# A change to a kernel

A Trainium2 kernel in Tile for eight cores. Each change is traced through the code before it is run; then its result is given, and at the end why.

## The inputs

From the reference program:

~~~python
kernel_name = 'mk_decoder_preln_d1_seqx_r4_519144'
~~~

The reference program's inputs, by name, type and shape, before any split over the cores:

~~~text
x: bfloat16 [4, 1024, 256]
ctx_768: bfloat16 [4, 77, 192]
L0_attn_wq: bfloat16 [256, 256]
L0_attn_wk: bfloat16 [256, 256]
L0_attn_wv: bfloat16 [256, 256]
L0_attn_wo: bfloat16 [256, 256]
L0_xattn_Wq: bfloat16 [256, 1024]
L0_xattn_Wk: bfloat16 [192, 1024]
L0_xattn_Wv: bfloat16 [192, 1024]
L0_xattn_Wo: bfloat16 [1024, 256]
L0_xattn_bo: bfloat16 [256]
L0_ffn_Wr: bfloat16 [256, 8]
L0_ffn_br: bfloat16 [8]
L0_ffn_W1: bfloat16 [8, 256, 1024]
L0_ffn_b1: bfloat16 [8, 1024]
L0_ffn_W2: bfloat16 [8, 1024, 256]
L0_ffn_b2: bfloat16 [8, 256]
~~~

## The kernel

This version passes the check below. Lines that stand in the diff are not repeated here, as marked.

~~~python
import numpy as np
from concourse import bass, mybir
from concourse.masks import make_identity
A = mybir.ActivationFunctionType
O = mybir.AluOpType
X = mybir.AxisListType.X
F32 = mybir.dt.float32
BF = mybir.dt.bfloat16
U32 = mybir.dt.uint32
H = 16
F = 32
EPS = 1e-5
GUARD = 2e-6
def input_shard_spec():
    return {
        "x": (("core_a", "core_b"), None, None),
        "ctx_768": (("core_a", "core_b"), None, None),
    }
def kernel(tc, ins, outs):
    nc = tc.nc
    out = outs[0]
    x = ins["x"]
    groups = [list(range(8))]
    from contextlib import ExitStack
    with ExitStack() as es:
        cst = es.enter_context(tc.sbuf_pool(name="cst", bufs=1))
        ps = es.enter_context(tc.psum_pool(name="ps", bufs=1))
        def ps2(shape, dt, name):
# ... lines 29 to 50 stand in the diff
        Wv = cst.tile([96, 2, 1024], BF, name="Wv")
        nc.sync.dma_start(out=Wk[:], in_=ins["L0_xattn_Wk"][:, :].rearrange("(a p) c -> p a c", p=96))
        nc.sync.dma_start(out=Wv[:], in_=ins["L0_xattn_Wv"][:, :].rearrange("(a p) c -> p a c", p=96))
        Wq = cst.tile([128, 2, 1024], BF, name="Wq")
        nc.sync.dma_start(out=Wq[:], in_=ins["L0_xattn_Wq"][:, :].rearrange("(a p) c -> p a c", p=128))
        Wo = cst.tile([128, 8, 256], BF, name="Wo")
        nc.sync.dma_start(out=Wo[:], in_=ins["L0_xattn_Wo"][:, :].rearrange("(a p) c -> p a c", p=128))
        bo = cst.tile([1, 256], BF, name="bo")
        nc.sync.dma_start(out=bo[:], in_=ins["L0_xattn_bo"][None, :])
        Wr = cst.tile([128, 2, 8], BF, name="Wr")
# ... lines 61 to 69 stand in the diff
            nc.sync.dma_start(out=W1[:, e], in_=ins["L0_ffn_W1"][e].rearrange("(a p) f -> p a f", p=128))
# ... lines 71 to 102 stand in the diff
        rstd = cst.tile([128, 8], F32, name="rstd")
        nmr = cst.tile([128, 8], F32, name="nmr")
        xn = att.tile([128, 8, 256], BF, name="xn")
        xnT = att.tile([128, 2, 1024], BF, name="xnT")
        def ln_stats(src, t, stats, mv):
            nc.vector.bn_stats(stats[:, t, :], src)
            nc.vector.bn_aggr(mv[:, t, :], stats[:, t, :])
        def ln_finish(sl, mv, sd, rstd, nmr):
# ... lines 111 to 131 stand in the diff
                for t in range(4):
                    nc.tensor.transpose(pt[:, c, t * 128:(t + 1) * 128], xn[:, 4 * b + t, c * 128:(c + 1) * 128], ident[:])
            nc.vector.tensor_copy(xnT[:, 0, b * 512:(b + 1) * 512], pt[:, 0, :])
            nc.scalar.copy(xnT[:, 1, b * 512:(b + 1) * 512], pt[:, 1, :])
        def proj(b, w):
            p = ps2([128, 4, 256], F32, "pj")
            for t in range(4):
# ... lines 139 to 189 stand in the diff
                nc.tensor.transpose(pt[:, t * 128:(t + 1) * 128], qt[:, t, 4 * g:4 * g + 4, :].rearrange("p h f -> p (h f)"), ident[:])
            nc.vector.tensor_copy(qT[g][:], pt[:])
        def ktrans(g, b):
# ... lines 193 to 215 stand in the diff
                nc.tensor.transpose(pt[:, c, 0:77], ctx[:, c * 96:(c + 1) * 96], ident[0:77, 0:77])
            nc.vector.tensor_copy(ctxT[:], pt[:, :, 0:77])
            for hf in range(2):
                p = ps1([128, 4, 77], F32, "pt")
# ... lines 220 to 300 stand in the diff
        rs2 = cst.tile([128, 4], F32, name="rs2")
        nm2 = cst.tile([128, 4], F32, name="nm2")
# ... lines 303 to 323 stand in the diff
            p = ps2([128, 2, 512], F32, "pj")
            for i in range(2):
# ... lines 326 to 356 stand in the diff
        rs3 = cst.tile([128, 4], F32, name="rs3")
# ... lines 358 to 381 stand in the diff
        mine = cst.tile([1, 8], F32, name="mine")
        nc.vector.tensor_copy(mine[:], pr[:])
        every = cst.tile([1, 8, 8], F32, name="every")
        with tc.collective(replica_groups=groups, shared_outs=[every[:]], sems=1) as cc:
# ... lines 386 to 392 stand in the diff
        nc.vector.tensor_tensor(sc8[:], every[:, bass.ds(base, 1), :].rearrange("p a f -> p (a f)"), every[:, bass.ds(base + 1, 1), :].rearrange("p a f -> p (a f)"), O.add)
        sc9 = cst.tile([1, 8], F32, name="sc9")
        nc.vector.scalar_tensor_tensor(sc9[:], sc8[:], 1.0 / 1024.0, brf[:], O.mult, O.add)
        mx = cst.tile([1, 8], F32, name="mx")
        mi = cst.tile([1, 8], U32, name="mi")
        nc.vector.max(mx[:], sc9[:])
        nc.vector.max_index(mi[:], mx[:], sc9[:])
        ET = mybir.EngineType
        ex = nc.values_load(mi[0:1, 0:1], engines=(ET.PE, ET.Activation, ET.DVE), min_val=0, max_val=7)
        W1v = W1[:].rearrange("p e a f -> p (e a f)")
        W2v = W2[:].rearrange("p e a c -> p (e a c)")
        hT = late.tile([128, 8, 512], BF, name="hT")
        pf = []
        for f2 in range(4):
            p = ps2([128, 2, 512], F32, "pj")
            for i in range(2):
                f = 2 * f2 + i
                for c in range(2):
                    nc.tensor.matmul(p[:, i, :], W1v[:, bass.ds(ex * 2048 + (c * 1024 + f * 128), 128)], x3T[:, c, :], start=(c == 0), stop=(c == 1))
                bias = b1f[:, bass.ds(ex * 8 + f, 1)]
                if i:
                    nc.scalar.activation(hT[:, f, :], p[:, i, :], A.Relu, bias=bias)
                else:
                    nc.vector.tensor_scalar(hT[:, f, :], p[:, i, :], bias, 0.0, O.add, O.max)
        py = ps2([128, 4, 256], F32, "pj")
        yo = late.tile([128, 4, 256], BF, name="yo")
        for t in range(4):
            nc.tensor.matmul(py[:, t, :], ones1[:], b2[:, bass.ds(ex * 256, 256)], start=True, stop=False)
            for f in range(8):
                nc.tensor.matmul(py[:, t, :], hT[:, f, t * 128:(t + 1) * 128], W2v[:, bass.ds(ex * 2048 + f * 256, 256)], start=False, stop=(f == 7))
            nc.vector.tensor_tensor(yo[:, t, :], py[:, t, :], h2[:, t, :], O.add)
        gat = late.tile([128, 8, 4, 256], BF, name="gat")
        ov = out[:, :, :].rearrange("b (h p t) c -> p (b h) t c", h=2, p=128)
        gv = gat[:].rearrange("p r t c -> p r (t c)")
        with tc.collective(replica_groups=groups, shared_outs=[gat[:]], sems=1) as cc:
            (recv,) = cc.sems
            inc = cc.remote_dma_broadcast_einops(gv, yo[:].rearrange("p t c -> p (t c)"), remote_sem=recv, repeat="R p f -> S p R f")
            cc.wait_inc(recv, inc, acquire=[gat[:]])
        nc.sync.dma_start(out=ov[:, 0:4], in_=gat[:, 0:4])
        nc.scalar.dma_start(out=ov[:, 4:8], in_=gat[:, 4:8])
~~~

## The check

Each version is built for the chip and then run in the instruction-level simulator with its race detector on. The run must end, and the outputs must be finite and agree with the reference within bounds. A version can fail by a data race, a semaphore race, a deadlock, NaN or inf, wrong values, a read of memory that it has not written, or a refusal by the build. The simulator fills memory that was never written with NaN and refuses most reads of bytes that still belong to an earlier tile. Tile gives a tile its slot at its first write; tiles of one tag take their slots in the order in which the code first writes them, while other ready work may be reordered; a deadlock over slots is found when the kernel is built.

## Change 1, to the kernel above

~~~diff
--- before.py
+++ after.py
@@ -29,22 +29,15 @@
             return ps.tile(shape, dt, name=name, tag="two", bufs=3)
         def ps1(shape, dt, name):
             return ps.tile(shape, dt, name=name, tag="one", bufs=2)
-        pid = nc.partition_id()
-        half = pid % 2
+        half = nc.sync.partition_id() % 2
+        half2 = nc.scalar.partition_id() % 2
         xt = cst.tile([128, 8, 256], BF, name="xt")
         xv = x[0]
         nc.sync.dma_start(out=xt[:, 0:4, :], in_=xv[bass.ds(half * 512, 512), :].rearrange("(p t) c -> p t c", p=128))
-        nc.scalar.dma_start(out=xt[:, 4:8, :], in_=xv[bass.ds(512 - half * 512, 512), :].rearrange("(p t) c -> p t c", p=128))
-        wraw = cst.tile([128, 3, 2, 256], BF, name="wraw")
-        for i, n in enumerate(("wq", "wk", "wv")):
-            nc.gpsimd.dma_start(out=wraw[:, i], in_=ins["L0_attn_" + n][:, :].rearrange("(a p) c -> p a c", p=128))
-        ident = cst.tile([128, 128], BF, name="ident")
-        make_identity(nc, ident[:])
-        mid = es.enter_context(tc.sbuf_pool(name="mid", bufs=1))
-        wop = mid.tile([128, 2, H, 32], BF, name="wop")
-        nc.gpsimd.memset(wop[:], 0.0)
-        for a in range(2):
-            nc.sync.dma_start(out=wop[:, a, :, 0:16], in_=ins["L0_attn_wo"][a * 128:(a + 1) * 128, :].rearrange("p (h d) -> p h d", h=H))
+        nc.scalar.dma_start(out=xt[:, 4:8, :], in_=xv[bass.ds(512 - half2 * 512, 512), :].rearrange("(p t) c -> p t c", p=128))
+        wraw = cst.tile([128, 4, 2, 256], BF, name="wraw")
+        for i, n in enumerate(("wq", "wk", "wv", "wo")):
+            nc.sync.dma_start(out=wraw[:, i], in_=ins["L0_attn_" + n][:, :].rearrange("(a p) c -> p a c", p=128))
         ctx = cst.tile([77, 192], BF, name="ctx")
         nc.sync.dma_start(out=ctx[:], in_=ins["ctx_768"][0])
         Wk = cst.tile([96, 2, 1024], BF, name="Wk")
@@ -61,9 +54,10 @@
         nc.sync.dma_start(out=Wr[:], in_=ins["L0_ffn_Wr"][:, :].rearrange("(a p) e -> p a e", p=128))
         br = cst.tile([1, 8], BF, name="br")
         nc.sync.dma_start(out=br[:], in_=ins["L0_ffn_br"][None, :])
-        b1 = cst.tile([128, 64], BF, name="b1")
-        with nc.allow_non_contiguous_dma("small bias load"):
-            nc.sync.dma_start(out=b1[:], in_=ins["L0_ffn_b1"][:, :].rearrange("e (f p) -> p (e f)", p=128))
+        b1r = cst.tile([64, 128], BF, name="b1r")
+        nc.sync.dma_start(out=b1r[:], in_=ins["L0_ffn_b1"][:, :].rearrange("e (f p) -> (e f) p", p=128))
+        b2 = cst.tile([1, 2048], BF, name="b2")
+        nc.sync.dma_start(out=b2[:], in_=ins["L0_ffn_b2"][:, :].rearrange("(o e) c -> o (e c)", o=1))
         W1 = cst.tile([128, 8, 2, 1024], BF, name="W1")
         W2 = cst.tile([128, 8, 8, 256], BF, name="W2")
         for e in range(8):
@@ -71,32 +65,26 @@
             nc.sync.dma_start(out=W2[:, e], in_=ins["L0_ffn_W2"][e].rearrange("(a p) c -> p a c", p=128))
         epst = cst.tile([128, 1], F32, name="epst")
         nc.vector.memset(epst[:], EPS)
-        ones1 = cst.tile([1, 128], BF, name="ones1")
-        nc.vector.memset(ones1[:], 1.0)
-        onesk = cst.tile([128, 64], BF, name="onesk")
-        nc.gpsimd.memset(onesk[:], 1.0)
-        nones = cst.tile([128, 32], BF, name="nones")
-        nc.gpsimd.memset(nones[:], -1.0)
-        onesf = cst.tile([128, 128], F32, name="onesf")
-        nc.gpsimd.memset(onesf[:], 1.0)
         gA = cst.tile([128, 1], F32, name="gA")
         nc.vector.memset(gA[:], -0.25 + GUARD)
         gD = cst.tile([128, 1], F32, name="gD")
         nc.vector.memset(gD[:], GUARD)
+        ones1 = cst.tile([1, 128], BF, name="ones1")
+        nc.vector.memset(ones1[:], 1.0)
+        ident = cst.tile([128, 128], BF, name="ident")
+        make_identity(nc, ident[:])
+        mid = es.enter_context(tc.sbuf_pool(name="mid", bufs=1))
+        Atok = mid.tile([128, 4, 256], BF, name="Atok")
+        AT = [mid.tile([128, 512], BF, name=f"AT{c}") for c in range(2)]
+        woT = mid.tile([128, 2, 256], BF, name="woT")
         es2 = es.enter_context(ExitStack())
         att = es2.enter_context(tc.sbuf_pool(name="att", bufs=1))
+        wk = es2.enter_context(tc.sbuf_pool(name="wk", bufs=1))
         qt = att.tile([128, 4, H, F], BF, name="qt")
         kt_ = att.tile([128, 8, H, F], BF, name="kt_")
-        nc.gpsimd.memset(qt[:], 0.0)
-        nc.gpsimd.memset(kt_[:], 0.0)
         Vn = att.tile([128, 8, H, F], BF, name="Vn")
-        nc.gpsimd.memset(Vn[:], 0.0)
-        V17 = att.tile([128, 8, H, 17], BF, name="V17")
-        nc.gpsimd.memset(V17[:, :, :, 16:17], 1.0)
-        mask = att.tile([128, 4, 32], BF, name="mask")
-        nc.gpsimd.memset(mask[:], 0.0)
-        for j in range(4):
-            nc.gpsimd.memset(mask[32 * j:32 * j + 32, j, :], 1.0)
+        nc.gpsimd.memset(qt[:, :, :, 23:32], 0.0)
+        nc.gpsimd.memset(qt[:, :, :, 22:23], 1.0)
         stats = cst.tile([128, 8, 6], F32, name="stats")
         mv = cst.tile([128, 8, 2], F32, name="mv")
         sd = cst.tile([128, 8], F32, name="sd")
@@ -111,21 +99,25 @@
             nc.scalar.activation(sd[:, sl], mv[:, sl, 1], A.Sqrt, bias=epst[:])
             nc.vector.reciprocal(rstd[:, sl], sd[:, sl])
             nc.vector.scalar_tensor_tensor(nmr[:, sl], mv[:, sl, 0], -1.0, rstd[:, sl], O.mult, O.mult)
-        for b in range(2):
+        def ln1(b):
             sl = slice(4 * b, 4 * b + 4)
             for t in range(4 * b, 4 * b + 4):
                 ln_stats(xt[:, t, :], t, stats, mv)
             ln_finish(sl, mv, sd, rstd, nmr)
             for t in range(4 * b, 4 * b + 4):
-                eng = nc.vector if t % 2 == 0 else nc.gpsimd
-                eng.tensor_scalar(xn[:, t, :], xt[:, t, :], rstd[:, t:t + 1], nmr[:, t:t + 1], O.mult, O.add)
+                i = t % 4
+                if i == 1:
+                    nc.scalar.activation(xn[:, t, :], xt[:, t, :], A.Identity, bias=nmr[:, t:t + 1], scale=rstd[:, t:t + 1])
+                else:
+                    eng = nc.gpsimd if i == 3 else nc.vector
+                    eng.tensor_scalar(xn[:, t, :], xt[:, t, :], rstd[:, t:t + 1], nmr[:, t:t + 1], O.mult, O.add)
         wT = att.tile([128, 2, 768], BF, name="wT")
-        for i in range(3):
+        def wtrans(i, dst):
             pt = ps1([128, 2, 256], BF, "pt")
             for c in range(2):
                 for a in range(2):
                     nc.tensor.transpose(pt[:, c, a * 128:(a + 1) * 128], wraw[:, i, a, c * 128:(c + 1) * 128], ident[:])
-            nc.scalar.copy(wT[:, :, i * 256:(i + 1) * 256], pt[:])
+            nc.scalar.copy(dst, pt[:])
         def xn_transpose(b):
             pt = ps1([128, 2, 512], BF, "pt")
             for c in range(2):
@@ -139,51 +131,41 @@
                 for c in range(2):
                     nc.tensor.matmul(p[:, t, :], xnT[:, c, (4 * b + t) * 128:(4 * b + t + 1) * 128], wT[:, c, w * 256:(w + 1) * 256], start=(c == 0), stop=(c == 1))
             return p
-        sqp = att
         def features(dst, p, isq, nmin):
             pv = p[:].rearrange("p t (h d) -> p t h d", h=H)
-            sq = sqp.tile([128, 64, 16], F32, name="sq", bufs=2)
+            sq = wk.tile([128, 64, 16], F32, name="sq", tag="yA", bufs=2)
             nc.scalar.activation(sq[:].rearrange("p a d -> p (a d)"), p[:].rearrange("p t c -> p (t c)"), A.Square)
-            n1 = sqp.tile([128, 4, H], F32, name="n1", bufs=2)
+            n1 = att.tile([128, 4, H], F32, name="n1", bufs=2)
             nc.vector.tensor_reduce(n1[:].rearrange("p t h -> p (t h)"), sq[:], X, O.add)
-            nc.vector.tensor_reduce(nmin, n1[:].rearrange("p t h -> p (t h)"), X, O.min)
-            nm = sqp.tile([128, 4, H], F32, name="nm", bufs=2)
+            nm = att.tile([128, 4, H], F32, name="nm", bufs=2)
             nc.vector.tensor_scalar(nm[:], n1[:], -1.0, None, O.add)
-            al = sqp.tile([128, 4, H], F32, name="al", bufs=2)
+            al = att.tile([128, 4, H], F32, name="al", bufs=2)
             nc.vector.reciprocal(al[:], nm[:])
             sc = al
             if isq:
-                sc = sqp.tile([128, 4, H], F32, name="al2", bufs=1)
+                sc = att.tile([128, 4, H], F32, name="al2", bufs=1)
                 nc.vector.tensor_scalar(sc[:], al[:], -2.0, None, O.mult)
             scb = sc[:].unsqueeze(3).to_broadcast([128, 4, H, 16])
             nc.vector.tensor_tensor(dst[:, :, :, 0:16], pv, scb, O.mult)
-            sq2 = sqp.tile([128, 64, 16], F32, name="sq", bufs=2)
+            sq2 = wk.tile([128, 64, 16], F32, name="sq", tag="yA", bufs=2)
             nc.scalar.activation(sq2[:].rearrange("p (t h) d -> p t h d", t=4), dst[:, :, :, 0:16], A.Square, scale=(0.5 if isq else 1.0))
-            n2 = sqp.tile([128, 4, H], F32, name="n2", bufs=2)
+            n2 = att.tile([128, 4, H], F32, name="n2", bufs=2)
             nc.vector.tensor_reduce(n2[:].rearrange("p t h -> p (t h)"), sq2[:], X, O.add)
-            f1 = sqp.tile([128, 4, H], F32, name="f1", bufs=2)
+            f1 = att.tile([128, 4, H], F32, name="f1", bufs=2)
             nc.vector.tensor_tensor(f1[:], n2[:], nm[:], O.mult)
             fo, ao = (16, 19) if isq else (19, 16)
             fh = dst[:, :, :, fo]
+            ah = dst[:, :, :, ao]
+            nc.gpsimd.tensor_copy(ah, al[:])
+            nc.gpsimd.tensor_copy(dst[:, :, :, ao + 1], ah)
+            nc.gpsimd.tensor_tensor(dst[:, :, :, ao + 2], al[:], ah, O.subtract)
             nc.vector.tensor_copy(fh, f1[:])
             nc.gpsimd.tensor_copy(dst[:, :, :, fo + 2], fh)
             nc.vector.tensor_tensor(dst[:, :, :, fo + 1], f1[:], fh, O.subtract)
-            ah = dst[:, :, :, ao]
-            nc.vector.tensor_copy(ah, al[:])
-            nc.gpsimd.tensor_copy(dst[:, :, :, ao + 1], ah)
-            nc.vector.tensor_tensor(dst[:, :, :, ao + 2], al[:], ah, O.subtract)
-            if not isq:
-                pass
-        nc.gpsimd.memset(qt[:, :, :, 22:23], 1.0)
-        nc.gpsimd.memset(kt_[:, :, :, 22:23], 0.5)
+            nc.vector.tensor_reduce(nmin, n1[:].rearrange("p t h -> p (t h)"), X, O.min)
         nmins = cst.tile([128, 4], F32, name="nmins")
         qT = [att.tile([128, 512], BF, name=f"qT{g}") for g in range(4)]
         kT = [att.tile([128, 1024], BF, name=f"kT{g}") for g in range(4)]
-        xn_transpose(0)
-        pq = proj(0, 0)
-        features(qt[:], pq, True, nmins[:, 0:1])
-        pk = proj(0, 1)
-        features(kt_[:, 0:4], pk, False, nmins[:, 1:2])
         def qtrans(g):
             pt = ps1([128, 512], BF, "pt")
             for t in range(4):
@@ -193,23 +175,49 @@
             pt = ps1([128, 512], BF, "pt")
             for t in range(4):
                 nc.tensor.transpose(pt[:, t * 128:(t + 1) * 128], kt_[:, 4 * b + t, 4 * g:4 * g + 4, :].rearrange("p h f -> p (h f)"), ident[:])
-            nc.scalar.copy(kT[g][:, b * 512:(b + 1) * 512], pt[:])
+            nc.vector.tensor_copy(kT[g][:, b * 512:(b + 1) * 512], pt[:])
         def vproj(b):
             pv = proj(b, 2)
             pvv = pv[:].rearrange("p t (h d) -> p t h d", h=H)
             nc.scalar.mul(Vn[:, 4 * b:4 * b + 4, :, 0:16], pvv, -1.0)
-            nc.vector.tensor_scalar(V17[:, 4 * b:4 * b + 4, :, 0:16], Vn[:, 4 * b:4 * b + 4, :, 0:16], -1.0, None, O.mult)
+        MU = att.tile([128, 4, 128], BF, name="MU")
+        mask = att.tile([128, 4, 32], BF, name="mask")
+        def mterm(g):
+            pm = ps1([128, 128], F32, "pt")
+            for k in range(8):
+                nc.tensor.matmul(pm[:], kt_[:, k, 4 * g:4 * g + 4, :].rearrange("p h f -> p (h f)"), Vn[:, k, 4 * g:4 * g + 4, :].rearrange("p h d -> p (h d)"), start=(k == 0), stop=(k == 7))
+            nc.vector.tensor_tensor(MU[:, g, :], pm[:], mask[:].rearrange("p j d -> p (j d)"), O.mult)
+        ln1(0)
+        nc.gpsimd.memset(kt_[:, :, :, 23:32], 0.0)
+        nc.gpsimd.memset(kt_[:, :, :, 22:23], 0.5)
+        nc.gpsimd.memset(Vn[:, :, :, 17:32], 0.0)
+        nc.gpsimd.memset(Vn[:, :, :, 16:17], -1.0)
+        nc.gpsimd.memset(mask[:], 0.0)
+        for j in range(4):
+            nc.gpsimd.memset(mask[32 * j:32 * j + 32, j, :], -1.0)
+        wtrans(0, wT[:, :, 0:256])
+        xn_transpose(0)
+        wtrans(1, wT[:, :, 256:512])
+        pq = proj(0, 0)
+        pk = proj(0, 1)
+        ln1(1)
+        features(qt[:], pq, True, nmins[:, 0:1])
+        xn_transpose(1)
+        features(kt_[:, 0:4], pk, False, nmins[:, 1:2])
         qtrans(0)
         ktrans(0, 0)
+        wtrans(2, wT[:, :, 512:768])
         vproj(0)
-        xn_transpose(1)
         pk = proj(1, 1)
         features(kt_[:, 4:8], pk, False, nmins[:, 2:3])
         vproj(1)
         ktrans(0, 1)
+        mterm(0)
         ctxT = cst.tile([96, 2, 77], BF, name="ctxT")
         KT = cst.tile([128, 8, 77], BF, name="KT")
-        VX = cst.tile([77, 1024], BF, name="VX")
+        VX = cst.tile([77, 16, 65], BF, name="VX")
+        b1f = cst.tile([128, 64], F32, name="b1f")
+        sel = cst.tile([8, 8, 77], BF, name="sel")
         def xkv():
             pt = ps1([96, 2, 78], BF, "pt")
             for c in range(2):
@@ -220,81 +228,107 @@
                 for i in range(4):
                     for c in range(2):
                         nc.tensor.matmul(p[:, i, :], Wk[:, c, (4 * hf + i) * 128:(4 * hf + i + 1) * 128], ctxT[:, c, :], start=(c == 0), stop=(c == 1))
-                nc.scalar.copy(KT[:, 4 * hf:4 * hf + 4, :], p[:])
+                nc.vector.tensor_copy(KT[:, 4 * hf:4 * hf + 4, :], p[:])
             for n in range(2):
-                p = ps1([77, 512], F32, "pt")
+                p = ps1([77, 8, 64], F32, "pt")
                 for c in range(2):
-                    nc.tensor.matmul(p[:], ctxT[:, c, :], Wv[:, c, n * 512:(n + 1) * 512], start=(c == 0), stop=(c == 1))
-                nc.vector.tensor_copy(VX[:, n * 512:(n + 1) * 512], p[:])
-        xkv()
-        woT = mid.tile([128, 4, 256], BF, name="woT")
-        for g in range(4):
-            pt = ps1([128, 256], BF, "pt")
-            for a in range(2):
-                nc.tensor.transpose(pt[:, a * 128:(a + 1) * 128], wop[:, a, 4 * g:4 * g + 4, :].rearrange("p h d -> p (h d)"), ident[:])
-            nc.scalar.copy(woT[:, g, :], pt[:])
-        MU = att.tile([128, 4, 4, 32], BF, name="MU")
-        MD = att.tile([128, 4, 4, 32], BF, name="MD")
-        nc.gpsimd.memset(MU[:], 0.0)
-        def mterm(g):
-            pm = ps1([128, 4, 17], F32, "pt")
-            for k in range(8):
-                nc.tensor.matmul(pm[:].rearrange("p j d -> p (j d)"), kt_[:, k, 4 * g:4 * g + 4, :].rearrange("p h f -> p (h f)"), V17[:, k, 4 * g:4 * g + 4, :].rearrange("p h d -> p (h d)"), start=(k == 0), stop=(k == 7))
-            nc.vector.tensor_tensor(MU[:, g, :, 0:16], pm[:, :, 0:16], mask[:, :, 0:16], O.mult)
-            nc.vector.tensor_tensor(MD[:, g], mask[:], pm[:, :, 16:17].to_broadcast([128, 4, 32]), O.mult)
-        for g in range(4):
-            if g:
-                qtrans(g)
-                ktrans(g, 0)
-                ktrans(g, 1)
-            mterm(g)
-        AT = [mid.tile([128, 512], BF, name=f"AT{g}") for g in range(4)]
-        wk = es2.enter_context(tc.sbuf_pool(name="wk", bufs=1))
-        NA = 18
-        unit = 0
-        for g in range(4):
-            U = ps1([128, 512], F32, "pt")
-            D = ps1([128, 512], F32, "pt")
-            nc.tensor.matmul(U[:], MU[:, g].rearrange("p j d -> p (j d)"), qT[g][:], start=True, stop=True)
-            nc.tensor.matmul(D[:], MD[:, g].rearrange("p j d -> p (j d)"), qT[g][:], start=True, stop=True)
-            for k in range(8):
-                S = wk.tile([128, 4, 512], BF, name="S", bufs=3)
-                for hp in range(2):
-                    sc = ps2([128, 2, 512], F32, "pj")
-                    for i in range(2):
-                        j = 2 * hp + i
-                        nc.tensor.matmul(sc[:, i, :], kT[g][32 * j:32 * j + 32, k * 128:(k + 1) * 128], qT[g][32 * j:32 * j + 32, :], start=True, stop=True)
-                    useA = (unit * NA) // 64 != ((unit + 1) * NA) // 64
-                    unit += 1
-                    sv = S[:, 2 * hp:2 * hp + 2, :]
-                    if useA:
-                        y = wk.tile([128, 2, 512], F32, name="yA", bufs=2)
-                        nc.scalar.activation(y[:], sc[:], A.Square)
-                        nc.scalar.activation(sv, y[:], A.Sqrt, bias=gA[:])
-                    else:
-                        c = wk.tile([128, 2, 512], BF, name="c", bufs=3)
-                        c1 = wk.tile([128, 2, 512], BF, name="c1", bufs=3)
-                        nc.vector.tensor_scalar(c[:], sc[:], -0.5, None, O.add)
-                        nc.vector.tensor_scalar(c1[:], c[:], 1.0, None, O.add)
-                        y = wk.tile([128, 2, 512], BF, name="yD", bufs=3)
-                        nc.vector.tensor_tensor(y[:], c[:], c1[:], O.mult)
-                        nc.scalar.activation(sv, y[:], A.Sqrt, bias=gD[:])
-                for j in range(4):
-                    nc.tensor.matmul(U[32 * j:32 * j + 32, :], Vn[:, k, 4 * g + j, :], S[:, j, :], start=False, stop=(k == 7), skip_group_check=True)
-                for j in range(4):
-                    nc.tensor.matmul(D[32 * j:32 * j + 32, :], nones[:], S[:, j, :], start=False, stop=(k == 7), skip_group_check=True)
-            rec = wk.tile([128, 512], F32, name="rec", bufs=2)
-            nc.vector.reciprocal(rec[:], D[:])
-            nc.vector.tensor_tensor(AT[g][:], U[:], rec[:], O.mult)
+                    nc.tensor.matmul(p[:].rearrange("p h d -> p (h d)"), ctxT[:, c, :], Wv[:, c, n * 512:(n + 1) * 512], start=(c == 0), stop=(c == 1))
+                nc.scalar.copy(VX[:, 8 * n:8 * n + 8, 0:64], p[:])
+            nc.gpsimd.memset(VX[:, :, 64:65], 1.0)
+            nc.gpsimd.tensor_copy(sel[:], ident[0:8, 0:8].unsqueeze(2).to_broadcast([8, 8, 77]))
+            nc.gpsimd.tensor_scalar(sel[:], sel[:], -1.0, None, O.mult)
+            pt = ps1([128, 64], BF, "pt")
+            nc.tensor.transpose(pt[:], b1r[:], ident[0:64, 0:64])
+            nc.vector.tensor_copy(b1f[:], pt[:])
+        steps = [(g, k) for g in range(4) for k in range(8)]
+        LAG = 3
+        NT1 = 18
+        Ucur = {}
+        def scores(s):
+            g, k = steps[s]
+            S = wk.tile([128, 4, 512], BF, name="S", bufs=LAG + 2)
+            t1 = (s * NT1) // 32 != ((s + 1) * NT1) // 32
+            scs = []
+            for hp in range(2):
+                sc = ps2([128, 2, 512], F32, "pj")
+                for i in range(2):
+                    j = 2 * hp + i
+                    nc.tensor.matmul(sc[:, i, :], kT[g][32 * j:32 * j + 32, k * 128:(k + 1) * 128], qT[g][32 * j:32 * j + 32, :], start=True, stop=True)
+                scs.append(sc)
+            c = wk.tile([128, 4, 512], BF, name="c", bufs=2)
+            c1 = wk.tile([128, 4, 512], BF, name="c1", bufs=2)
+            yd = wk.tile([128, 4, 512], BF, name="yD", bufs=2)
+            if t1:
+                y = wk.tile([128, 2, 512], F32, name="yA", bufs=2)
+                nc.scalar.activation(y[:], scs[0][:], A.Square)
+                nc.vector.tensor_scalar(c[:, 2:4, :], scs[1][:], -0.5, None, O.add)
+                nc.vector.tensor_scalar(c1[:, 2:4, :], c[:, 2:4, :], 1.0, None, O.add)
+                nc.gpsimd.tensor_tensor(yd[:, 2:4, :], c[:, 2:4, :], c1[:, 2:4, :], O.mult)
+                nc.scalar.activation(S[:, 0:2, :], y[:], A.Sqrt, bias=gA[:])
+                return lambda: nc.scalar.activation(S[:, 2:4, :], yd[:, 2:4, :], A.Sqrt, bias=gD[:]), S
+            nc.vector.tensor_scalar(c[:, 0:2, :], scs[0][:], -0.5, None, O.add)
+            nc.vector.tensor_scalar(c[:, 2:4, :], scs[1][:], -0.5, None, O.add)
+            nc.vector.tensor_scalar(c1[:], c[:], 1.0, None, O.add)
+            nc.gpsimd.tensor_tensor(yd[:, 2:4, :], c[:, 2:4, :], c1[:, 2:4, :], O.mult)
+            nc.vector.tensor_tensor(yd[:, 0:2, :], c[:, 0:2, :], c1[:, 0:2, :], O.mult)
+            return lambda: nc.scalar.activation(S[:], yd[:], A.Sqrt, bias=gD[:]), S
+        def finish(g):
+            U = Ucur.pop(g)
+            us = wk.tile([128, 512], BF, name="us", bufs=2)
+            nc.vector.tensor_copy(us[:], U[:])
+            pt = ps1([128, 4, 4, 32], BF, "pt")
+            for t in range(4):
+                nc.tensor.transpose(pt[:, t].rearrange("p j d -> p (j d)"), us[:, t * 128:(t + 1) * 128], ident[:])
+            rec = wk.tile([128, 4, 4], F32, name="rec", bufs=2)
+            nc.vector.reciprocal(rec[:], pt[:, :, :, 16])
+            nc.vector.tensor_tensor(Atok[:, :, 64 * g:64 * g + 64].rearrange("p t (j d) -> p t j d", j=4), pt[:, :, :, 0:16], rec[:].unsqueeze(3).to_broadcast([128, 4, 4, 16]), O.mult)
+            if g % 2:
+                c = g // 2
+                pt = ps1([128, 512], BF, "pt")
+                for t in range(4):
+                    nc.tensor.transpose(pt[:, t * 128:(t + 1) * 128], Atok[:, t, c * 128:(c + 1) * 128], ident[:])
+                nc.vector.tensor_copy(AT[c][:], pt[:])
+        def accum(s, S):
+            g, k = steps[s]
+            if k == 0:
+                Ucur[g] = ps1([128, 512], F32, "pt")
+                nc.tensor.matmul(Ucur[g][:], MU[:, g, :], qT[g][:], start=True, stop=True)
+            U = Ucur[g]
+            for j in range(4):
+                nc.tensor.matmul(U[32 * j:32 * j + 32, :], Vn[:, k, 4 * g + j, :], S[:, j, :], start=False, stop=(k == 7), skip_group_check=True)
+            if k == 7:
+                finish(g)
+        pend = []
+        late_sqrt = None
+        for s in range(32):
+            fn, S = scores(s)
+            if late_sqrt is not None:
+                late_sqrt()
+            late_sqrt = fn
+            pend.append((s, S))
+            g, k = steps[s]
+            if g < 3:
+                if k == 1:
+                    qtrans(g + 1)
+                if k == 2:
+                    ktrans(g + 1, 0)
+                if k == 3:
+                    ktrans(g + 1, 1)
+                if k == 4:
+                    mterm(g + 1)
+            if s == 6:
+                wtrans(3, woT[:])
+            if s == 14:
+                xkv()
+            if len(pend) > LAG:
+                accum(*pend.pop(0))
+        late_sqrt()
+        while pend:
+            accum(*pend.pop(0))
         es2.close()
         late = es.enter_context(tc.sbuf_pool(name="late", bufs=1, reuse_waits="tile"))
-        b2 = late.tile([1, 2048], BF, name="b2")
-        nc.sync.dma_start(out=b2[:], in_=ins["L0_ffn_b2"][:, :].rearrange("(o e) c -> o (e c)", o=1))
         h1 = late.tile([128, 4, 256], F32, name="h1")
         po = ps2([128, 4, 256], F32, "pj")
-        for t in range(4):
-            for g in range(4):
-                nc.tensor.matmul(po[:, t, :], AT[g][:, t * 128:(t + 1) * 128], woT[:, g, :], start=(g == 0), stop=(g == 3))
         st2 = cst.tile([128, 4, 6], F32, name="st2")
         mv2 = cst.tile([128, 4, 2], F32, name="mv2")
         sd2 = cst.tile([128, 4], F32, name="sd2")
@@ -303,21 +337,30 @@
         xn2 = late.tile([128, 4, 256], BF, name="xn2")
         x2T = late.tile([128, 2, 512], BF, name="x2T")
         for t in range(4):
+            for c in range(2):
+                nc.tensor.matmul(po[:, t, :], AT[c][:, t * 128:(t + 1) * 128], woT[:, c, :], start=(c == 0), stop=(c == 1))
             nc.vector.tensor_tensor(h1[:, t, :], po[:, t, :], xt[:, t, :], O.add)
             ln_stats(h1[:, t, :], t, st2, mv2)
         ln_finish(slice(0, 4), mv2, sd2, rs2, nm2)
-        def norm_T(h, rs, nm, xo, xT):
-            for t in range(4):
-                if t % 2:
+        dmy = cst.tile([128, 1], F32, name="dmy")
+        nc.scalar.activation(dmy[:], sd2[:, 0:1], A.Exp, scale=0.0)
+        def norm_T(h, rs, nm, xo, xT, acc=None):
+            for t in range(4):
+                if t == 1:
                     nc.scalar.activation(xo[:, t, :], h[:, t, :], A.Identity, bias=nm[:, t:t + 1], scale=rs[:, t:t + 1])
                 else:
-                    nc.vector.tensor_scalar(xo[:, t, :], h[:, t, :], rs[:, t:t + 1], nm[:, t:t + 1], O.mult, O.add)
+                    eng = nc.gpsimd if t == 3 else nc.vector
+                    eng.tensor_scalar(xo[:, t, :], h[:, t, :], rs[:, t:t + 1], nm[:, t:t + 1], O.mult, O.add)
             pt = ps1([128, 2, 512], BF, "pt")
-            for t in range(4):
+            for c in range(2):
+                for t in range(4):
+                    nc.tensor.transpose(pt[:, c, t * 128:(t + 1) * 128], xo[:, t, c * 128:(c + 1) * 128], ident[:])
+            if acc is None:
+                nc.vector.tensor_copy(xT[:, 0, :], pt[:, 0, :])
+                nc.scalar.copy(xT[:, 1, :], pt[:, 1, :])
+            else:
                 for c in range(2):
-                    nc.tensor.transpose(pt[:, c, t * 128:(t + 1) * 128], xo[:, t, c * 128:(c + 1) * 128], ident[:])
-            nc.vector.tensor_copy(xT[:, 0, :], pt[:, 0, :])
-            nc.scalar.copy(xT[:, 1, :], pt[:, 1, :])
+                    nc.scalar.activation(xT[:, c, :], pt[:, c, :], A.Copy, accum_out=acc[:, c:c + 1])
         norm_T(h1, rs2, nm2, xn2, x2T)
         qx = late.tile([128, 8, 512], BF, name="qx")
         for q2 in range(4):
@@ -326,31 +369,63 @@
                 pp = 2 * q2 + i
                 for c in range(2):
                     nc.tensor.matmul(p[:, i, :], Wq[:, c, pp * 128:(pp + 1) * 128], x2T[:, c, :], start=(c == 0), stop=(c == 1))
-            if q2 % 2:
-                nc.scalar.copy(qx[:, 2 * q2:2 * q2 + 2, :], p[:])
-            else:
-                nc.vector.tensor_copy(qx[:, 2 * q2:2 * q2 + 2, :], p[:])
+            nc.vector.tensor_copy(qx[:, 2 * q2, :], p[:, 0, :])
+            nc.scalar.copy(qx[:, 2 * q2 + 1, :], p[:, 1, :])
+        mxt = late.tile([128, 2, 4, 8], BF, name="mxt")
+        mT = [late.tile([8, 512], BF, name=f"mT{hf}") for hf in range(2)]
+        def maxima(hf):
+            for t in range(4):
+                p = ps2([128, 2, 512], F32, "pj")
+                pv = p[:, :, 0:308].rearrange("p b (h k) -> p b h k", h=4)
+                for i in range(8):
+                    pp, hh = 4 * hf + i // 2, i % 2
+                    nc.tensor.matmul(pv[:, i // 4, i % 4, :], qx[64 * hh:64 * hh + 64, pp, t * 128:(t + 1) * 128], KT[64 * hh:64 * hh + 64, pp, :], start=True, stop=True)
+                nc.vector.tensor_reduce(mxt[:, hf, t, :].rearrange("p (b h) -> p b h", b=2), pv, X, O.max)
+            pt = ps1([8, 512], BF, "pt")
+            for t in range(4):
+                nc.tensor.transpose(pt[:, t * 128:(t + 1) * 128], mxt[:, hf, t, :], ident[:])
+            nc.vector.tensor_copy(mT[hf][:], pt[:])
         XT = late.tile([128, 8, 512], BF, name="XT")
-        for pp in range(8):
+        def xunit(pp):
             p = ps2([77, 2, 512], F32, "pj")
             for hh in range(2):
-                nc.tensor.matmul(p[:, hh, :], KT[64 * hh:64 * hh + 64, pp, :], qx[64 * hh:64 * hh + 64, pp, :], start=True, stop=True)
+                nc.tensor.matmul(p[:, hh, :], KT[64 * hh:64 * hh + 64, pp, :], qx[64 * hh:64 * hh + 64, pp, :], start=True, stop=False, skip_group_check=True)
+            for hh in range(2):
+                nc.tensor.matmul(p[:, hh, :], sel[:, (2 * pp + hh) % 8, :], mT[pp // 4][:], start=False, stop=True, skip_group_check=True)
             E = late.tile([77, 2, 512], BF, name="E", bufs=3)
             nc.scalar.activation(E[:], p[:], A.Exp, scale=0.125)
-            U = ps1([128, 512], F32, "pt")
-            D = ps1([128, 512], F32, "pt")
-            for hh in range(2):
-                nc.tensor.matmul(U[64 * hh:64 * hh + 64, :], VX[:, (2 * pp + hh) * 64:(2 * pp + hh + 1) * 64], E[:, hh, :], start=True, stop=True)
-                nc.tensor.matmul(D[64 * hh:64 * hh + 64, :], onesk[0:77, :], E[:, hh, :], start=True, stop=True)
-            rec = late.tile([128, 512], F32, name="rec", bufs=2)
-            nc.vector.reciprocal(rec[:], D[:])
-            nc.vector.tensor_tensor(XT[:, pp, :], U[:], rec[:], O.mult)
+            return E
+        def xpv(pp, E):
+            p = ps2([128, 2, 512], F32, "pj")
+            pv = p[:, :, 0:260].rearrange("p b (t h d) -> p b t h d", t=2, h=2)
+            for t in range(4):
+                for hh in range(2):
+                    nc.tensor.matmul(pv[:, t // 2, t % 2, hh, :], E[:, hh, t * 128:(t + 1) * 128], VX[:, 2 * pp + hh, :], start=True, stop=True)
+            rec = late.tile([128, 2, 2, 2], F32, name="rec", bufs=2)
+            nc.vector.reciprocal(rec[:], pv[:, :, :, :, 64])
+            xo = late.tile([128, 2, 2, 2, 64], BF, name="xo", bufs=2)
+            for b in range(2):
+                nc.vector.tensor_tensor(xo[:, b], pv[:, b, :, :, 0:64], rec[:, b].unsqueeze(3).to_broadcast([128, 2, 2, 64]), O.mult)
+            return xo
+        def xtr(pp, xo):
+            pt = ps1([128, 512], BF, "pt")
+            for t in range(4):
+                nc.tensor.transpose(pt[:, t * 128:(t + 1) * 128], xo[:, t // 2, t % 2].rearrange("p h d -> p (h d)"), ident[:])
+            nc.scalar.copy(XT[:, pp, :], pt[:])
+        maxima(0)
+        Es = [xunit(0)]
+        maxima(1)
+        xos = []
+        for pp in range(8):
+            if pp < 7:
+                Es.append(xunit(pp + 1))
+            xos.append(xpv(pp, Es[pp]))
+            if pp:
+                xtr(pp - 1, xos[pp - 1])
+        xtr(7, xos[7])
+        nc.scalar.activation(dmy[:], sd2[:, 0:1], A.Sqrt, scale=0.0)
         h2 = late.tile([128, 4, 256], F32, name="h2")
         po = ps2([128, 4, 256], F32, "pj")
-        for t in range(4):
-            nc.tensor.matmul(po[:, t, :], ones1[:], bo[:], start=True, stop=False)
-            for pp in range(8):
-                nc.tensor.matmul(po[:, t, :], XT[:, pp, t * 128:(t + 1) * 128], Wo[:, pp, :], start=False, stop=(pp == 7))
         st3 = cst.tile([128, 4, 6], F32, name="st3")
         mv3 = cst.tile([128, 4, 2], F32, name="mv3")
         sd3 = cst.tile([128, 4], F32, name="sd3")
@@ -358,24 +433,19 @@
         nm3 = cst.tile([128, 4], F32, name="nm3")
         xn3 = late.tile([128, 4, 256], BF, name="xn3")
         x3T = late.tile([128, 2, 512], BF, name="x3T")
-        for t in range(4):
-            nc.vector.tensor_tensor(h2[:, t, :], po[:, t, :], h1[:, t, :], O.add)
-            ln_stats(h2[:, t, :], t, st3, mv3)
-        ln_finish(slice(0, 4), mv3, sd3, rs3, nm3)
         Wrf = cst.tile([128, 2, 8], F32, name="Wrf")
         nc.gpsimd.tensor_copy(Wrf[:], Wr[:])
         brf = cst.tile([1, 8], F32, name="brf")
         nc.gpsimd.tensor_copy(brf[:], br[:])
-        b1f = cst.tile([128, 64], F32, name="b1f")
-        nc.gpsimd.tensor_copy(b1f[:], b1[:])
-        pc = ps1([128, 2], F32, "pt")
-        for c in range(2):
-            for t in range(4):
-                nc.tensor.matmul(pc[:, c:c + 1], h2[:, t, c * 128:(c + 1) * 128], rs3[:, t:t + 1], start=(t == 0), stop=False)
-            for t in range(4):
-                nc.tensor.matmul(pc[:, c:c + 1], onesf[:], nm3[:, t:t + 1], start=False, stop=(t == 3))
+        for t in range(4):
+            nc.tensor.matmul(po[:, t, :], ones1[:], bo[:], start=True, stop=False)
+            for pp in range(8):
+                nc.tensor.matmul(po[:, t, :], XT[:, pp, t * 128:(t + 1) * 128], Wo[:, pp, :], start=False, stop=(pp == 7))
+            nc.vector.tensor_tensor(h2[:, t, :], po[:, t, :], h1[:, t, :], O.add)
+            ln_stats(h2[:, t, :], t, st3, mv3)
+        ln_finish(slice(0, 4), mv3, sd3, rs3, nm3)
         cs = cst.tile([128, 2], F32, name="cs")
-        nc.vector.tensor_copy(cs[:], pc[:])
+        norm_T(h2, rs3, nm3, xn3, x3T, acc=cs)
         pr = ps1([1, 8], F32, "pt")
         for c in range(2):
             nc.tensor.matmul(pr[:], cs[:, c:c + 1], Wrf[:, c, :], start=(c == 0), stop=(c == 1))
@@ -386,7 +456,6 @@
             (recv,) = cc.sems
             inc = cc.remote_dma_broadcast_einops(every[:], mine[:], remote_sem=recv, repeat="R p f -> S p R f")
             cc.wait_inc(recv, inc, acquire=[every[:]])
-        norm_T(h2, rs3, nm3, xn3, x3T)
         pb = nc.vector.partition_id()
         base = (pb // 2) * 2
         sc8 = cst.tile([1, 8], F32, name="sc8")
~~~

### Trace

1. Hunks in order.
- Partition ids are read per engine (`half`, `half2`). `wraw` grows to 4 weights. `wop`, `onesk`, `nones` and `onesf` go.
- `b1r` is loaded by rows, and `b2` moves to `cst`.
- `Atok`, `AT` (2 tiles) and `woT` (2 blocks) are in `mid`. `wk` opens early, and `sq` shares tag "yA".
- `V17`, `MD` and `D` go. `Vn` column 16 holds -1 and `mask` holds -1.
- The scores loop becomes `scores`/`accum`/`finish`, with LAG 3, S bufs 5 and c/c1/yD bufs 2. `U` sits in PSUM tag "one" (2 slots).
- Cross attention gains `maxima`, `sel`, `xunit`, `xpv` and `xtr`, on tags "two" and "one".
- The router takes column sums through `accum_out`. `norm_T` moves before the collective.

2. Are all columns of `qt`, `kt_` and `Vn` written before use? `features` writes columns 0:16 and 16..21. The memsets write 22 and 23:32 of `qt` and `kt_`. For `Vn`, `vproj` writes 0:16, and the memsets write 16:17 and 17:32. The union is 0..31 in each case, all before `qtrans(0)`, `ktrans(0, 0)` and `mterm(0)`.

3. Signs. `mterm` forms the sum of kt·(-V), then multiplies by -1, giving +V on the diagonal blocks. Column 16 is (-1)(-1)=+1 times the key features, which is the old `MD`. `accum` then adds `Vn`·S with column 16 equal to -1, which is the old `nones` term. `finish` transposes `us` and divides columns 0:16 by column 16. Column 64g+16j+d of `Atok` is head 4g+j. `woT[:, c, :]` holds input rows c*128.. by outputs, so the 2-block contraction matches. The values hold.

4. Slots of S (5). Iteration s writes S(s) only if `t1`; otherwise `late_sqrt` writes it in s+1. At s+1 the tiles through s-3 have been accumulated, so s-2, s-1, s and s+1 are live: four. Trip s=0: no accum. s=3: `pend` has 4 entries, and accum(0) follows `ktrans(1, 1)`. s=31: accum(28); the tail then runs the last sqrt before accum(29..31). No cycle. For yD, scores(s+2) needs yD(s), read by `late_sqrt` in iteration s+1, which precedes it.

5. Tag "one": U(g) holds one slot. `qtrans`, `ktrans`, `mterm`, `wtrans(3)` and `xkv` cycle through the other, each tile drained by a copy. In `finish`, `us` reads U before `pt` is filled, so U frees for the second `pt`. U(1) comes at s=11, after finish(0) at s=10. Tag "two" takes 3×4096 B = 6 banks, and "one" takes 2. That makes 8 banks exactly.

6. SBUF bytes per partition, padded to 32, over the tiles shown.
- cst: seven 4096 tiles = 28672, W1+W2 = 65536, ctx/bo/Wr/br/b1r = 1216, and constants, ident and ones1 = 608. LN1 statistics and nmins are 384, and ctxT/KT/VX/b1f/sel are 5152. The later statistics and dmy are 480, and the router tiles 544. Sum 102592.
- mid: 2048+2048+1024 = 5120.
- att: 20480+8192+3072+2816+12288+1280 = 48128.
- wk: 8192+20480+24576+2048+128 = 55424.
- The total is 211264, against about 208 KiB = 212992 usable. It fits by about 1,600 B. The later phase replaces att and wk with roughly 70 KiB.

7. Operand legality. GpSimd touches only SBUF: `yd`, `sel`, `VX` and `xn` are all SBUF. The `b1r` transpose is [64,128] to [128,64] with a 64×64 identity. `sel[:, h, :]` is [8,77] against `mT` [8,512], contracting over 8, and yields -max per head. VectorE reads one PSUM input in each `xpv` instruction. `accum_out` is [128,1] in float32. `mxt` is a bf16 maximum, not a sum. The build has nothing certain to refuse here.

8. `xpv`: `p[:, :, 0:260]` is 1040 B per bank, with E and VX on 77 rows from partition 0. All eight matmuls share that row start, and each is its own group, so clearing bits does not lose data. E (3 slots) and xo (2 slots) are released in time: xtr(pp-1) follows xpv(pp) and precedes xpv(pp+1).

9. `maxima`: which bank does each row tile write? `i, hh = i % 2`, with operands `qx[64 * hh:64 * hh + 64, ...]` and `KT[64 * hh:64 * hh + 64, ...]`, writing `pv[:, i // 4, i % 4, :]`. First trips: i=0 uses rows 0..63 and writes bank 0, floats 0..76. i=1 uses rows 64..127 and writes bank 0, floats 77..153. i=2 is rows 0..63 again, bank 0. Last: i=7 is rows 64..127, bank 1. Both row tiles write one bank over all four quadrants, 77 float columns each.

10. Does anything order i=0 and i=1? Both are TensorE, between them stands only queue order, and matmuls on different row groups run concurrently, starting a few ns apart. The Trainium skill's PSUM page says different row tiles may not access one bank at the same time, that software must keep them apart, and that two such writes into one bank × quadrant raise the collision error at 4 or more columns. In-order completion does not help, because the overlap itself is the fault. Tile gives two TensorE instructions only queue order and exempts exactly this case from its safety.

11. Did the earlier code avoid it? The old and new `sc[:, i, :]` put adjacent 32-row tiles in different banks, and the old `p[:, hh, :]` put hh=0 and hh=1 in different banks. Within a score tile, `maxima` is thus a new layout. `xunit` also mixes them: the KT product for hh=1 (rows 64..127) and the `sel` product for hh=1 (rows 0..7) both write bank 1, with one matmul between them. That would be a weaker second instance, if the two products were in one tiling mode.

12. The router sum now uses bf16-rounded values over 512 tokens per core. The error averages small, but the routing margin is not shown. `ln_finish` writes the scales before `norm_T`.

13. Forecast. The dataflow, slots and space close. The unordered row-tile writes in `maxima`, repeated on every t and hf, form a PSUM bank conflict on any schedule and would be met before any output comparison. The remaining doubt is whether the detector tracks row tiles within TensorE.

Verdict before the run: it fails with a data race (chance of passing: 27 in 100).

### Result

The version failed with a data race.

~~~text
concourse.bass_interp.WorkerRaceCondition: Worker process crashed during simulation: 1 (exit code 1), 2 (exit code 1), 3 (exit code 1), 4 (exit code 1), 5 (exit code 1), 6 (exit code 1), 7 (exit code 1), 8 (exit code 1)
Worker 1 raised bass_rust.PsumBankConflict: PSUM bank conflict (core 0): PE WRITE(pj_1360) and the earlier PE WRITE(pj_1360) both use PSUM bank 6, partitions 0-31, and nothing orders them: the earlier instruction is PE instruction #984 and engine PE is only synchronized with PE instructions through #968. PSUM collision: two Tensor Engine matmuls from different row tiles (stationary operands at SBUF partitions 0 and 64, tiling mode 64x128) write the same PSUM bank quadrant (partitions 0-127 and 0-127) without ordering. The PE array runs different row tiles of one tiling mode concurrently; on tr [cut]
Prior Instruction I-1361 :  PE Matmult wait:S[Activation_88]>=95 out=[dt.float32@pj_1360_set:[[1024, 128], [1, 77]]] in=[dt.bfloat16@KT_423_set:[[616, 64], [1, 77]], dt.bfloat16@qx_1327_set:[[4096, 64], [1, 128]]] start_tensor_calc=True stop_tensor_calc=True tile_size=(64, 128) tile_position=(0, 0) ldweights=False  layer=timed_kernel
Current Instruction I-1362 :  PE Matmult out=[dt.float32@pj_1360_set+77:[[1024, 128], [1, 77]]] in=[dt.bfloat16@KT_423_set+39424:[[616, 64], [1, 77]], dt.bfloat16@qx_1327_set+262144:[[4096, 64], [1, 128]]] start_tensor_calc=True stop_tensor_calc=True tile_size=(64, 128) tile_position=(64, 0) ldweights=False  layer=timed_kernel
Prior Instruction Traceback:
File "kernel.py", line 415, in kernel
maxima(0)
File "kernel.py", line 382, in maxima
nc.tensor.matmul(pv[:, i // 4, i % 4, :], qx[64 * hh:64 * hh + 64, pp, t * 128:(t + 1) * 128], KT[64 * hh:64 * hh + 64, pp, :], start=True, stop=True)
~~~

## Trying a fix

Step 9 found it: I-1361 and I-1362 are `maxima` products i=0 and i=1, row tiles 0 and 64, both in bank 6. The bank must follow `hh`. Step 11's `sel` products get full-height operands, so none sits on a separate row tile. The message is cut.

~~~diff
--- before.py
+++ after.py
@@ -218,5 +218,5 @@
         VX = cst.tile([77, 16, 65], BF, name="VX")
         b1f = cst.tile([128, 64], F32, name="b1f")
-        sel = cst.tile([8, 8, 77], BF, name="sel")
+        sel = cst.tile([128, 8, 77], BF, name="sel")
         def xkv():
             pt = ps1([96, 2, 78], BF, "pt")
@@ -236,5 +236,5 @@
                 nc.scalar.copy(VX[:, 8 * n:8 * n + 8, 0:64], p[:])
             nc.gpsimd.memset(VX[:, :, 64:65], 1.0)
-            nc.gpsimd.tensor_copy(sel[:], ident[0:8, 0:8].unsqueeze(2).to_broadcast([8, 8, 77]))
+            nc.gpsimd.tensor_copy(sel[:], ident[:, 0:8].unsqueeze(2).to_broadcast([128, 8, 77]))
             nc.gpsimd.tensor_scalar(sel[:], sel[:], -1.0, None, O.mult)
             pt = ps1([128, 64], BF, "pt")
@@ -373,5 +373,7 @@
             nc.scalar.copy(qx[:, 2 * q2 + 1, :], p[:, 1, :])
         mxt = late.tile([128, 2, 4, 8], BF, name="mxt")
-        mT = [late.tile([8, 512], BF, name=f"mT{hf}") for hf in range(2)]
+        mT = [late.tile([128, 512], BF, name=f"mT{hf}") for hf in range(2)]
+        for hf in range(2):
+            nc.gpsimd.memset(mT[hf][:], 0.0)
         def maxima(hf):
             for t in range(4):
@@ -380,10 +382,10 @@
                 for i in range(8):
                     pp, hh = 4 * hf + i // 2, i % 2
-                    nc.tensor.matmul(pv[:, i // 4, i % 4, :], qx[64 * hh:64 * hh + 64, pp, t * 128:(t + 1) * 128], KT[64 * hh:64 * hh + 64, pp, :], start=True, stop=True)
-                nc.vector.tensor_reduce(mxt[:, hf, t, :].rearrange("p (b h) -> p b h", b=2), pv, X, O.max)
+                    nc.tensor.matmul(pv[:, hh, i // 2, :], qx[64 * hh:64 * hh + 64, pp, t * 128:(t + 1) * 128], KT[64 * hh:64 * hh + 64, pp, :], start=True, stop=True)
+                nc.vector.tensor_reduce(mxt[:, hf, t, :].rearrange("p (h b) -> p b h", b=2), pv, X, O.max)
             pt = ps1([8, 512], BF, "pt")
             for t in range(4):
                 nc.tensor.transpose(pt[:, t * 128:(t + 1) * 128], mxt[:, hf, t, :], ident[:])
-            nc.vector.tensor_copy(mT[hf][:], pt[:])
+            nc.vector.tensor_copy(mT[hf][0:8, :], pt[:])
         XT = late.tile([128, 8, 512], BF, name="XT")
         def xunit(pp):
~~~

Rows 0..63 now write only bank 0 of each `maxima` tile and rows 64..127 only bank 1. The reduce stores column 2*(i//2)+hh = i, so `sel` still picks the right head. The taller `sel` and `mT` keep their bytes per partition, and rows 8..127 contribute zero. The main doubts are faults after `maxima` that never ran, above all the router margin and the later `accum_out` path. Chance of passing: 76 in 100.

The patched version passed the check.

The run confirms that one row tile per bank clears the conflict in `maxima` and that the outputs agree with the reference; the patched version was not run on a chip. The run hardly tests the new order of the maxima: a maximum shifts all 77 scores of one head and token alike and cancels when `xpv` divides by column 64. That order rests on the index count above. It cures the fault and keeps the whole change. The taller `sel` and `mT` are a precaution; they add two memsets.

## Why change 1 failed

The Trainium skill's PSUM page decides it: different row tiles of one tiling mode may not write one bank quadrant unordered. Disjoint columns do not help, and in-order completion does not remove the overlap. Before the change `maxima` did not exist, and the attention products put adjacent row tiles in different banks. The fault is real on the chip: the page records error 1004 for such writes at 4 or more fp32 columns, and these have 77.

The trace in hindsight. The forecast was right. Steps 9 and 10 decided it.

Step 2 says "all before `qtrans(0)`, `ktrans(0, 0)` and `mterm(0)`". In the code `vproj(0)` and the second `kt_` features follow `ktrans(0, 0)`; those bytes are still written before the calls that read them.

Step 5 says "each tile drained by a copy"; `mterm` drains `pm` with `nc.vector.tensor_tensor`.

The detector doubt in step 13 is settled. The second instance, which step 11 calls weaker, is none by the message's rule. The message's rule is for row tiles of one tiling mode, while the stationary operands there span 64 and 8 rows. What a chip does with that pair is not shown.

To carry over. When matmuls on different row tiles are packed into one PSUM tile, check that no bank quadrant receives writes from two row tiles of one tiling mode with nothing ordering them; disjoint columns and TensorE queue order do not protect it.
